# A change to a kernel

A Trainium2 kernel in raw Bass. Each change is traced through the code before it is run; then its result is given, and at the end why.

## The inputs

From the reference program:

~~~python
kernel_name = 'mk_decoder_postln_d2_seqx_r4_c6d460'
~~~

The reference program's inputs, by name, type and shape:

~~~text
x: float32 [4, 512, 512]
ctx_1024: float32 [4, 512, 256]
L0_attn_q_w: float32 [512, 512]
L0_attn_q_b: float32 [512]
L0_attn_k_w: float32 [512, 512]
L0_attn_k_b: float32 [512]
L0_attn_v_w: float32 [512, 512]
L0_attn_v_b: float32 [512]
L0_attn_o_w: float32 [512, 512]
L0_attn_o_b: float32 [512]
L0_xattn_in_proj_w: float32 [512, 256]
L0_xattn_conv_w: float32 [512, 1, 4]
L0_xattn_conv_b: float32 [512]
L0_xattn_x_proj_w: float32 [48, 512]
L0_xattn_dt_proj_w: float32 [512, 16]
L0_xattn_dt_proj_b: float32 [512]
L0_xattn_A_log: float32 [512, 16]
L0_xattn_D: float32 [512]
L0_ffn_w_fc: float32 [1280, 512]
L0_ffn_w_proj: float32 [512, 1280]
L1_attn_weight_qkv: float32 [768, 512]
L1_attn_weight_proj: float32 [512, 512]
L1_xattn_Wq: float32 [512, 2048]
L1_xattn_Wk: float32 [256, 2048]
L1_xattn_Wv: float32 [256, 2048]
L1_xattn_Wo: float32 [2048, 512]
L1_xattn_gq: float32 [128]
L1_xattn_gk: float32 [128]
L1_ffn_lut: float32 [16]
L1_ffn_gate_idx: int32 [1376, 512]
L1_ffn_up_idx: int32 [1376, 512]
L1_ffn_down_idx: int32 [512, 1376]
~~~

## The kernel

This version passes the check below. Parts that the changes do not touch are left out, as marked.

~~~python
from contextlib import ExitStack
import numpy as np
import concourse.bass as bass
from concourse import mybir
F32 = mybir.dt.float32
F32R = mybir.dt.float32r
I32 = mybir.dt.int32
U32 = mybir.dt.uint32
ALU = mybir.AluOpType
ACT = mybir.ActivationFunctionType
AX = mybir.AxisListType
P = 128
B, S, D = 4, 512, 512
KD = D // P
NT = S // P
# ... lines 16 to 19 left out
DI, NST, DTR, KW = 512, 16, 16, 4
KI = DI // P
F0 = 1280
KF0 = F0 // P
KVH, QPK = 4, 4
# ... lines 25 to 40 left out
START = 1
STORED0 = 16
def after(c, per, k):
    return c * per + k
def tiles(n, size=P):
    return [(k, k * size, min(size, n - k * size)) for k in range((n + size - 1) // size)]
class Space:
    def __init__(self, nc, at):
        self.nc, self.at = nc, at
    def __call__(self, name, shape, dt=F32):
        t = self.nc.alloc_sbuf_tensor_at(name, shape, dt, offset=self.at)
        size = 4
        for n in shape[1:]:
            size *= n
        self.at += (size + 31) // 32 * 32
        return t
def build(nc, io, stages=5):
# ... lines 58 to 61 left out
    with ExitStack() as ctx:
        sems = []
        def sem(name):
            sems.append(ctx.enter_context(nc.semaphore(name)))
            return sems[-1]
        bank = [ctx.enter_context(nc.psum_tensor(f"bank{i}", [P, 512], F32)) for i in range(8)]
# ... lines 68 to 73 left out
        xc = sb("xc", [P, 2, NT, D])
# ... lines 75 to 86 left out
        x_loaded = [sem("x_loaded0"), sem("x_loaded1")]
        ln_sum = sem("ln_sum")
# ... lines 89 to 93 left out
        stored = sem("stored")
        a_full = sem("a_full")
        a_done = sem("a_done")
        v_full = sem("v_full")
        stage_loaded = [sem(f"stage_loaded{n}") for n in range(5)]
# ... lines 99 to 118 left out
        PER_A = [28, 4 + KF0, 16, len(TILES4), 4 + KF1]
        RING = [2, 4, 4, 3, 4]
        PER_V = [16, 4, 4, 4 * XH + 4, KF1 + 4]
        PER_T = [8, 4, 4, 4, 4]
        A0, V0, T0 = ([sum(per[:n]) * B for n in range(6)] for per in (PER_A, PER_V, PER_T))
        L0 = [16 * n for n in (16, 2, 2, 5, 2)]
        def x_count(n, i):
            return 16 * (n * B // 2 + i + 1)
        def hold(eng):
            eng.sem_inc(passed, 1)
        def ln_first(dve, T, k, free, psum, x, scalar=None):
            dve.wait_ge(ln_out, START + free)
            if scalar is None:
                dve.tensor_tensor(rsum[:, k, :], psum, x, ALU.add).then_inc(ln_sum, 1)
            else:
                dve.scalar_tensor_tensor(rsum[:, k, :], psum, scalar, x, ALU.mult, ALU.add)\
                    .then_inc(ln_sum, 1)
            dve.wait_ge(ln_sum, START + T + 1)
# ... lines 137 to 140 left out
        def ln_pool(pool, T, k):
            pool.wait_ge(ln_moments, START + T + 1)
            hold(pool)
            pool.tensor_scalar(rstd[:, k, 1:2], mv[:, k, 1:2], LN_EPS, None, ALU.add).then_inc(ln_eps, 1)
            pool.wait_ge(ln_eps, START + T + 1)
            pool.tensor_tensor(rstd[:, k, 0:1], rstd[:, k, 1:2], mhalf[:, 0:1], ALU.pow).then_inc(ln_rstd, 1)
        def ln_last(dve, T, k, dst):
            dve.wait_ge(ln_rstd, START + T + 1)
            dve.tensor_scalar(dst, rsum[:, k, :], mv[:, k, 0:1], rstd[:, k, 0:1],
                              ALU.subtract, ALU.mult).then_inc(ln_out, 1)
# ... lines 151 to 188 left out
        rz_ready = sem("rz_ready"); attn_ready = sem("attn_ready")
        dA_ready = sem("dA_ready"); dBu_ready = sem("dBu_ready")
        scanned = sem("scanned"); hC_ready = sem("hC_ready"); y_added = sem("y_added")
        silu_ready = sem("silu_ready"); y_sum = sem("y_sum"); y_gated = sem("y_gated")
        NU = (NST // 2) * KI
        NW = NST
        def unit_of(U):
            w, e = U // 2, U % 2
            return w, w % (NST // 2), 2 * (w // (NST // 2)) + e, e
        s2 = Space(nc, shared_end)
        w1 = s2("w1", [P, KD, F0]); w2 = s2("w2", [P, KF0, D])
        q2 = s2("q2", [P, KF0, D], F32R)
        s3w_at = s2.at
        s3w = Space(nc, s3w_at)
        q1 = s2("q1", [P, KD, F0], F32R)
        am = s2("am", [P, 2, 4])
        tneg = Space(nc, s2.at)("tneg", [P, KD * F0])
        wabs = Space(nc, s2.at)("wabs", [P, KD * F0])
        hr = s2("hr", [P, 2, S]); h2 = s2("h2", [P, 2, S])
        x_hi = s2("x_hi", [P, KD, S], F32R); x_lo = s2("x_lo", [P, KD, S], F32R)
        s2h = Space(nc, shared_end)
        h_hi = s2h("h_hi", [P, KF0, S], F32R); h_lo = s2h("h_lo", [P, KF0, S], F32R)
        abs_sum = sem("abs_sum"); abs_all = sem("abs_all"); thr_set = sem("thr_set")
        tern_n = sem("tern_n"); tern = sem("tern")
        x_split = sem("x_split"); h2_ready = sem("h2_ready"); h_rounded = sem("h_rounded"); h_ready = sem("h_ready")
        s3 = Space(nc, shared_end)
        wqkv = s3w("wqkv", [P, KD, QKV]); wpr = s3w("wpr", [P, KD, D])
        qkv = s3("qkv", [P, B, QKV])
        prod = s3("prod", [P, 2, KVH, QPK, HD])
        pv = s3("pv", [P, 2, KVH, QPK, HD])
        sc = s3("sc", [P, B * H0, B])
        smax = s3("smax", [P, B * H0]); ssum = s3("ssum", [P, B * H0])
        at3 = s3("at3", [P, B, D])
        at3T = s3("at3T", [P, KD, S])
        sce = s3("sce", [P, B * H0, B])
        pr_ready = sem("pr_ready"); sc_ready = sem("sc_ready")
        sm_max = sem("sm_max"); sm_sub = sem("sm_sub"); sm_exp = sem("sm_exp"); sm_sum = sem("sm_sum"); sm_one = sem("sm_one")
        p3_ready = sem("p3_ready"); at_first = sem("at_first"); pv_ready = sem("pv_ready"); at_added = sem("at_added")
        PAIRS = B * (B + 1) // 2
# ... lines 228 to 232 left out
        s4 = Space(nc, shared_end)
        oT = s4("oT", [P, XH, S]); woh = s4("woh", [P, 2, D])
        oT_end = s4.at
        s5w = Space(nc, oT_end)
# ... lines 237 to 244 left out
        early_at = s4.at
        ctx4 = s4("ctx4", [P, KC, S]); g2 = s4("g2", [P, 4]); lut = s4("lut_sb", [P, LUT])
        s4w = Space(nc, SBUF_END - 4 * (KD + 2 * KC) * XI)
# ... lines 248 to 254 left out
        s5 = Space(nc, shared_end)
        wg_lo = Space(nc, s5w.at)("wg_lo", [P, KD, F1], F32R); wg = s5w("wg", [P, KD, F1])
        wu_lo = Space(nc, s5w.at)("wu_lo", [P, KD, F1], F32R); wu = s5w("wu", [P, KD, F1])
        wdn_lo = Space(nc, s5w.at)("wdn_lo", [P, KF1, D], F32R); wdn = s5w("wdn", [P, KF1, D])
        wg_hi = s5w("wg_hi", [P, KD, F1], F32R); wu_hi = s5w("wu_hi", [P, KD, F1], F32R)
        wdn_hi = s5w("wdn_hi", [P, KF1, D], F32R)
        y_hi = Space(nc, xT_at)("y_hi", [P, KD, S], F32R); y_lo = s5("y_lo", [P, KD, S], F32R)
# ... lines 262 to 279 left out
        def rows_of(t, c):
# ... lines 281 to 284 left out
        def _(sp):
            def load_chunk(n, c, p, view):
                if n in (1, 4):
                    sp.wait_ge(stored, STORED0 + 16 * (n - 1) * B + 16 * (c + 1))
                sp.wait_ge(ln_sum, START + T0[n] + after(c, PER_T[n], -PER_T[n]))
                sp.dma_start(xc[:, p, :, :], view(kept[n - 1], c)).then_inc(x_loaded[p], 16)
            def weights(n, dst, src):
                sp.dma_start(dst[:], src.rearrange("(k p) n -> p k n", p=P)).then_inc(stage_loaded[n], 16)
            def simple_stage(n, view):
                with sp.Fori(0, B // 2) as i:
                    for p in range(2):
                        load_chunk(n, 2 * i + p, p, view)
            for dst, name in ((ident, "c_ident"), (blockmask, "c_block"), (hmask, "c_hmask")):
                sp.dma_start(dst[:], io[name]).then_inc(consts_in, 16)
            def load_x(c, p, src):
                sp.dma_start(xc[:, p, :, :], src[bass.ds(c, 1), :, :].rearrange("a (t p) d -> p (a t) d", p=P))\
                    .then_inc(x_loaded[p], 16)
            for dst, name in ((w_in, "w_in"), (wq, "wq"), (w_xp, "w_xp"), (wk, "wk"), (wv, "wv"), (wo, "wo")):
                sp.dma_start(dst[:], io[name].rearrange("(k p) n -> p k n", p=P)).then_inc(stage_loaded[0], 16)
            sp.dma_start(w_dt[:], io["w_dt"]).then_inc(stage_loaded[0], 16)
            for dst, name in ((qb, "q_b"), (cb, "conv_b"), (dtb, "dt_b"), (Dc, "D")):
                sp.dma_start(dst[:], io[name]).then_inc(stage_loaded[0], 16)
            for n, name in enumerate(("k_b", "v_b", "o_b")):
                sp.dma_start(rows[:, n, :], io[name].rearrange("(a d) -> a d", a=1)).then_inc(stage_loaded[0], 16)
            sp.dma_start(cw[:], io["conv_w"].rearrange("(k p) n -> p k n", p=P)).then_inc(stage_loaded[0], 16)
            sp.dma_start(A[:], io["A_log"].rearrange("(k p) n -> p k n", p=P)).then_inc(stage_loaded[0], 16)
            with sp.Fori(0, B // 2) as i:
                for p in range(2):
                    c = 2 * i + p
                    sp.wait_ge(conv_done, START + after(c, KI, 0))
                    load_x(c, p, x_in)
                    sp.dma_start(ctxT[:, :, :], io["ctxT"][bass.ds(c, 1), :, :].rearrange("a (k p) s -> p (a k) s", p=P))\
                        .then_inc(ctx_loaded, 16)
                    sp.wait_ge(xdbl_copied, START + c + 1)
                    sp.dma_start(bc_dram[bass.ds(c, 1), :, :, :].rearrange("a e n s -> (a e n) s"),
                                 xdbl[DTR:DTR + 2 * NST, :]).then_inc(xdbl_stored, 16)
                    sp.wait_ge(xdbl_stored, START + 16 * (c + 1))
                    hold(sp)
                    for w in range(NW):
                        q = w % (NST // 2)
                        sp.wait_ge(hC_ready, START + after(c, NU, max(0, 2 * (w - 1))))
                        sp.dma_start(Bb[:, w % 2, :, :], bc_dram[bass.ds(c, 1), 0, 2 * q:2 * q + 2, :]
                                     .rearrange("a n s -> (a n) s").partition_broadcast(P)).then_inc(b_loaded[w % 2], 16)
# ... lines 328 to 335 stand in the diff
                weights(3, wxq, io["Wq"]); weights(3, wxk, io["Wk"]); weights(3, wxv, io["Wv"])
            if stages >= 4:
                for n, name in enumerate(("gq", "gk")):
                    sp.dma_start(g2[:, n:n + 1], io[name]).then_inc(stage_loaded[3], 16)
                sp.dma_start(lut[:, :], io["lut"].partition_broadcast(P)).then_inc(lut_in, 16)
                def store_unit(c, hh):
                    sp.dma_start(w_dram.rearrange("(u p n) -> u p n", p=P, n=UL)[bass.ds(c * XH + hh, 1), :, :]
                                 .rearrange("a p n -> p (a n)"), val[:, 0, :]).then_inc(w_out, 16)
                def load_wo(c, hh):
                    sp.wait_ge(wo_used, START + after(c, XH - 1, max(0, hh - 1)))
                    sp.dma_start(woh[:, hh % 2, :], io["Wo"][hh * P:(hh + 1) * P, :]).then_inc(wo_loaded[hh % 2], 16)
                for c in range(B):
                    for p in (c % 2,):
                        sp.dma_start(ctx4[:, :, :], io["ctxT"][bass.ds(c, 1), :, :].rearrange("a (k p) s -> p (a k) s", p=P))\
                            .then_inc(ctx4_loaded, 16)
                        sp.wait_ge(stored, STORED0 + 48 * B)
                        load_chunk(3, c, p, rows_of)
                        for hh in range(XH):
                            sp.wait_ge(lut_step, START + after(c, 19 * XH, 19 * hh))
                            sp.dma_start(idx[:, :], io["idx"][bass.ds(c * XH + hh, 1), :, :].rearrange("a p n -> p (a n)"))\
# ... lines 356 to 358 left out
                        if c == B - 1 and stages >= 5:
                            load_chunk(4, 0, 0, rows_of)
                        for hh in range(2):
                            load_wo(c, hh)
                        sp.wait_ge(lut_step, START + after(c, 19 * XH, 19 * XH))
# ... lines 364 to 366 left out
            if stages >= 5:
                for c in range(1, B):
                    load_chunk(4, c, c % 2, rows_of)
            sp.wait_ge(stored, STORED0 + 16 * B * stages)
        @block.tensor
        def _(pe):
            def group(dst, pairs, inc=None):
                for k, (l, r) in enumerate(pairs):
                    m = pe.matmul(dst, l, r, start=(k == 0), stop=(k == len(pairs) - 1))
                if inc is not None:
                    m.then_inc(inc, 1)
            def a_bank(n, c, k):
                pe.wait_ge(a_done, START + A0[n] + after(c, PER_A[n], max(0, k + 1 - RING[n])))
                return bank[k % RING[n]]
            def a_ready(n, c, k):
                pe.wait_ge(a_done, START + A0[n] + after(c, PER_A[n], k + 1))
            def turn(n, c, k0, src, loaded, count):
                pe.wait_ge(loaded, START + count)
                for k in range(KD):
                    d = a_bank(n, c, k0 + k)
                    for t in range(NT):
                        m = pe.transpose(d[:, t * P:(t + 1) * P], src[:, t, k * P:(k + 1) * P], ident[:, :])
                    m.then_inc(a_full, 1)
            pe.wait_ge(consts_in, START + 48)
            pe.wait_ge(stored, STORED0)
            pe.wait_ge(ones_set, START + 1)
            pe.wait_ge(stage_loaded[0], START + L0[0])
            with pe.Fori(0, B // 2) as i:
                for p in range(2):
# ... lines 396 to 412 left out
                    pe.wait_ge(ln_sum, START + after(c, 8, 0))
# ... lines 414 to 418 left out
                    def keys_values(g):
                        pe.wait_ge(a_done, START + after(c, PER_A[0], 24))
# ... lines 421 to 430 left out
                    def attend(g):
                        pe.wait_ge(attn_ready, START + after(c, 4, max(0, g - 1)))
                        group(bank[2 + g % 2][:, :], [(kvb[:, g, :], qp[:, g, :])], v_full)
                    def project_out(t):
                        pe.wait_ge(attn_ready, START + after(c, 4, 4))
                        pe.wait_ge(ln_sum, START + after(c, 8, max(0, t - 1)))
                        group(bank[2 + t % 2][:, :], [(attnT[:, k, t * P:(t + 1) * P], wo[:, k, :]) for k in range(KD)]
                              + [(ones[0:1, :], rows[0:1, 2, :])], v_full)
# ... lines 439 to 441 left out
                    for U in range(NU):
# ... lines 443 to 467 left out
                        if U in (25, 27):
                            project_out((U - 21) // 2)
                        w, q, et, e = unit_of(U)
                        if q == 0 and et >= 2:
                            pe.wait_ge(y_sum, START + after(c, KI, e + 1))
                        pe.wait_ge(hC_ready, START + after(c, NU, U + 1))
                        pe.matmul(bank[4 + e][:, :], ident[:, :], h[:, U % HR, 0, :], start=(q == 0), stop=False)
                        pe.matmul(bank[4 + e][:, :], ident[:, :], h[:, U % HR, 1, :], start=False, stop=(q == NST // 2 - 1))\
                            .then_inc(y_added, 1)
                    pe.wait_ge(y_gated, START + after(c, KI, KI))
                    for t in range(NT):
                        pe.wait_ge(ln_sum, START + after(c, 8, 4 + max(0, t - 1)))
                        for k in range(KI):
# ... lines 481 to 501 stand in the diff
                    for p in range(2):
                        c = 2 * i + p
                        turn(2, c, 0, xc[:, p], x_loaded[p], x_count(2, i))
                        a_ready(2, c, 3)
                        for b in range(B):
                            for n in range(2):
                                d = a_bank(2, c, 4 + 2 * b + n)
                                group(d[:, 0:QKV // 2], [(xT[:, k, b * P:(b + 1) * P], wqkv[:, k, n * QKV // 2:(n + 1) * QKV // 2])
                                                         for k in range(KD)], a_full)
                        pe.wait_ge(ln_sum, START + T0[2] + after(c, 4, 0))
                        for b in range(B):
                            pe.wait_ge(at_first, START + after(c, B, b + 1))
                            pe.wait_ge(at_added, START + after(c, ADDS, adds_to(b + 1)))
                            d = a_bank(2, c, 12 + b)
                            for k in range(KD):
                                m = pe.transpose(d[:, k * P:(k + 1) * P], at3[:, b, k * P:(k + 1) * P], ident[:, :])
                            m.then_inc(a_full, 1)
                            a_ready(2, c, 12 + b)
                            group(bank[4 + b][:, :], [(at3T[:, k, b * P:(b + 1) * P], wpr[:, k, :]) for k in range(KD)], v_full)
            if stages >= 4:
                pe.wait_ge(stage_loaded[3], START + L0[3])
                def turn5(c):
                    pe.wait_ge(x_loaded[c % 2], START + x_count(4, c // 2))
                    for k in range(KD):
                        for t in range(NT):
                            m = pe.transpose(bank[k][:, t * P:(t + 1) * P], xc[:, c % 2, t, k * P:(k + 1) * P], ident[:, :])
                        m.then_inc(a_full, 1)
                for c in range(B):
                    for i, p in ((c // 2, c % 2),):
                        def bank4(*name):
                            k = TILES4[name]
                            pe.wait_ge(a_done, START + A0[3] + after(c, PER_A[3], max(0, k - 2)))
# ... lines 534 to 536 left out
                        def keys(g):
                            for t in range(NT):
                                d = bank4("k", g, t)
                                group(d[:, :], [(ctx4[:, k, t * P:(t + 1) * P], wxk[:, k, g * 512:(g + 1) * 512]) for k in range(KC)], a_full)
                        def values(g):
                            for t in range(NT):
                                d = bank4("v", g, t)
                                group(d[:, :], [(ctx4[:, k, t * P:(t + 1) * P], wxv[:, k, g * 512:(g + 1) * 512]) for k in range(KC)], a_full)
                        def queries(hh):
                            d = bank4("q", hh)
                            group(d[:, :], [(wxq[:, k, hh * P:(hh + 1) * P], xT[:, k, :]) for k in range(KD)], a_full)
                        def turn_keys(hh):
# ... lines 549 to 552 left out
                            m.then_inc(a_full, 1)
# ... lines 554 to 564 left out
                        def turn_weights(hh):
                            pe.wait_ge(p_ready, START + after(c, 4 * XH, 4 * hh + 4))
                            for k in range(NT):
# ... lines 568 to 570 left out
                                m.then_inc(a_full, 1)
# ... lines 572 to 578 left out
                        pe.wait_ge(x_loaded[p], START + x_count(3, i))
                        for k in range(KD):
# ... lines 581 to 583 left out
                            m.then_inc(a_full, 1)
# ... lines 585 to 605 left out
                        pe.wait_ge(ln_sum, START + T0[3] + after(c, 4, 0))
# ... lines 607 to 609 left out
                        for hh in range(XH):
                            pe.wait_ge(wo_loaded[hh % 2], START + 16 * after(c, XH // 2, hh // 2 + 1))
                            for t in range(NT):
                                m = pe.matmul(bank[4 + t][:, :], oT[:, hh, t * P:(t + 1) * P], woh[:, hh % 2, :],
                                              start=(hh == 0), stop=(hh == XH - 1))
                                if hh == XH - 1:
                                    m.then_inc(v_full, 1)
                                elif t == NT - 1:
                                    m.then_inc(wo_used, 1)
            if stages >= 5:
                def three(c, dst, w_hi, w_lo, f0, fw, inc):
                    for k in range(KD):
                        pe.wait_ge(a_done, START + A0[4] + after(c, PER_A[4], k + 1))
# ... lines 623 to 628 left out
                def gate_up(c, f, f0, fw):
# ... lines 630 to 632 left out
                    if f >= 2:
                        pe.wait_ge(a_done, START + A0[4] + after(c, PER_A[4], 4 + f - 1))
# ... lines 635 to 639 left out
                def down(c, f, fw):
# ... lines 641 to 643 left out
                    for t in range(NT):
                        if f == 0:
                            pe.wait_ge(ln_sum, START + T0[4] + after(c, 4, t + 1 - 4))
# ... lines 647 to 650 left out
                        if f == KF1 - 1:
                            m.then_inc(v_full, 1)
                    if f < KF1 - 1:
                        m.then_inc(down_used, 1)
                for c in range(B):
# ... lines 656 to 659 left out
                    if c + 1 < B:
                        pe.wait_ge(a_done, START + A0[4] + after(c, PER_A[4], PER_A[4]))
# ... lines 662 to 665 left out
        def _(act):
            def filled(n, c, k):
                act.wait_ge(a_full, START + A0[n] + after(c, PER_A[n], k + 1))
                return bank[k % RING[n]]
            def bring(dst, src, **more):
                act.activation(dst, src, ACT.Copy, **more).then_inc(a_done, 1)
            act.wait_ge(stage_loaded[0], START + L0[0])
# ... lines 673 to 675 left out
            with act.Fori(0, B // 2) as i:
                for p in range(2):
# ... lines 678 to 682 left out
                    act.wait_ge(ln_sum, START + after(c, 8, 0))
                    for k in range(KD):
                        d = filled(0, c, 4 + k)
                        bring(xT[:, k, :], d[:, :])
                    def exp_relu(j, k, bias, minus):
                        d = filled(0, c, k)
# ... lines 689 to 692 left out
                        act.activation(er[:, j % 2, 0, :], er[:, j % 2, 0, :], ACT.Exp, scale=-1.0).then_inc(a_done, 1)
# ... lines 694 to 703 left out
                    for et in range(KI):
                        d = filled(0, c, 12 + et)
                        act.activation(dt[:, et, :], d[:, :], ACT.Relu, bias=dtb[:, et:et + 1])
                        act.activation(e_t[:, et, :], d[:, :], ACT.Abs, bias=dtb[:, et:et + 1]).then_inc(a_done, 1)
                    for et in range(KI):
                        act.wait_ge(a_done, START + A0[0] + after(c, PER_A[0], 12 + et + 1))
# ... lines 710 to 713 left out
                    for U in range(NU):
# ... lines 715 to 717 left out
                        for n in range(2):
                            act.wait_ge(scanned, START + after(c, 2 * NU, max(0, 2 * U + n - 1)))
                            act.activation(bank[6 + n][:, :], dt[:, et, :], ACT.Exp,
                                           scale=A[:, et, 2 * q + n:2 * q + n + 1]).then_inc(dA_ready, 1)
                        if U in (0, 1, 3, 4):
                            j = U - U // 3
                            exp_relu(KD + j, 16 + j, 0.0, 0.0)
                        if U in (6, 7, 9, 10):
                            t = (U - 6) // 3 * 2 + U % 3
                            d = filled(0, c, 20 + t)
                            bring(va[:, t, :, 0:P], d[:, :].rearrange("p (g e) -> p g e", g=4))
                        if U in (21, 22):
                            act.wait_ge(qk_ready, START + after(c, 8, 8))
                            for g in (2 * U - 42, 2 * U - 41):
                                d = filled(0, c, 24 + g)
                                bring(er[:, g // 2, g % 2, :], d[:, :])
                    for et in range(KI):
# ... lines 735 to 753 stand in the diff
                        for f in range(KF0):
                            d = filled(1, c, 4 + f)
                            act.wait_ge(h2_ready, START + after(c, KF0, max(0, f - 1)))
                            act.activation(hr[:, f % 2, :], d[:, :], ACT.Relu, scale=am[:, 1, 0:1]).then_inc(a_done, 1)
# ... lines 758 to 763 stand in the diff
                    act.dma_start(dst[:], io[name].rearrange("(k p) n -> p k n", p=P)).then_inc(stage_loaded[2], 16)
                act.wait_ge(stage_loaded[2], START + L0[2])
                with act.Fori(0, B // 2) as i:
                    for p in range(2):
                        c = 2 * i + p
                        for k in range(KD):
                            d = filled(2, c, k)
                            bring(xT[:, k, :], d[:, :])
                        def projected(b):
                            for n in range(2):
                                d = filled(2, c, 4 + 2 * b + n)
                                bring(qkv[:, b, n * QKV // 2:(n + 1) * QKV // 2], d[:, 0:QKV // 2])
# ... lines 776 to 779 left out
                        def turned(b):
                            d = filled(2, c, 12 + b)
                            bring(at3T[:, :, b * P:(b + 1) * P], d[:, :].rearrange("p (k s) -> p k s", k=KD))
                        act.wait_ge(at_first, START + after(c, B, 0))
                        act.wait_ge(at_added, START + after(c, ADDS, 0))
                        act.wait_ge(ln_sum, START + T0[2] + after(c, 4, 0))
# ... lines 786 to 797 left out
            if stages >= 4:
                act.wait_ge(stage_loaded[3], START + L0[3])
                for c in range(B):
                    for p in (c % 2,):
                        def got(*name):
                            k = TILES4[name]
                            act.wait_ge(a_full, START + A0[3] + after(c, PER_A[3], k + 1))
                            return bank[k % 3][:, :]
                        def keys(g):
                            act.wait_ge(k_scaled, START + after(c, 16, 4 * g))
                            for t in range(NT):
                                bring(kt4[:, t, :], got("k", g, t))
# ... lines 810 to 819 left out
                        def exps(hh):
                            for t in range(NT):
                                act.wait_ge(nmax_ready, START + after(c, 4 * XH, 4 * hh + t + 1))
                                act.activation(p4[:, t, :], bank[4 + t][:, :], ACT.Exp, bias=sm4[:, 4 + t:5 + t],
                                               scale=rq[:, hh % 2, 1, t:t + 1], accum_out=sm4[:, 8 + t:9 + t]).then_inc(p_exp, 1)
# ... lines 825 to 845 left out
            if stages >= 5:
                act.wait_ge(a_done, START + A0[4])
# ... lines 848 to 856 left out
                def y_turned(c):
                    for k in range(KD):
                        act.wait_ge(a_full, START + A0[4] + after(c, PER_A[4], k + 1))
# ... lines 860 to 872 left out
                for c in range(B):
                    for f, f0, fw in tiles(F1):
                        act.wait_ge(a_full, START + A0[4] + after(c, PER_A[4], 4 + f + 1))
                        act.wait_ge(h5_ready, START + after(c, KF1, max(0, f - 1)))
                        act.activation(sg[0:fw, f % 2, :], bank[f % 2][0:fw, :], ACT.Silu).then_inc(a_done, 1)
# ... lines 878 to 887 left out
                        elif c:
                            act.wait_ge(v_full, START + V0[4] + after(c, PER_V[4], 0))
# ... lines 890 to 893 left out
        def _(dve):
            def norms(n, c, psum_of, x_of, dst_of, k0, v0, scalar=None, between=()):
                def first(t):
                    dve.wait_ge(v_full, START + V0[n] + after(c, PER_V[n], v0 + t + 1))
# ... lines 898 to 915 left out
            with dve.Fori(0, B // 2) as i:
                for p in range(2):
                    c = 2 * i + p
                    for et in range(KI):
                        cv = h[:, et // 2, et % 2, :]
                        dve.wait_ge(a_done, START + A0[0] + after(c, PER_A[0], et + 1))
                        dve.wait_ge(y_added, START + after(c, NU, 0))
# ... lines 923 to 928 left out
                    def elu(j):
                        dve.wait_ge(a_done, START + A0[0] + after(c, PER_A[0], (8 if j < KD else 12) + j + 1))
                        dst = qp[:, j, :] if j < KD else kp[:, j - KD, :]
                        dve.tensor_tensor(dst, er[:, j % 2, 0, :], er[:, j % 2, 1, :], ALU.add).then_inc(qk_ready, 1)
                    for j in range(KD):
                        elu(j)
                    for et in range(KI):
                        dve.wait_ge(sp_e, START + after(c, KI, et + 1))
                        dve.tensor_scalar(rest_of(et), e_t[:, et, :], 1.0, -1.0, ALU.add, ALU.add).then_inc(sp_d, 1)
# ... lines 938 to 940 left out
                    for et in range(KI):
                        dve.wait_ge(sp_l, START + after(c, KI, et + 1))
                        dve.wait_ge(sp_s, START + after(c, KI, et + 1))
                        dve.tensor_tensor(du[:, et, :], du[:, et, :], rest_of(et), ALU.add).then_inc(sp_a, 1)
                        dve.wait_ge(sp_a, START + after(c, KI, et + 1))
                        dve.tensor_tensor(dt[:, et, :], dt[:, et, :], du[:, et, :], ALU.add).then_inc(dt_ready, 1)
                    def unit(U):
                        w, q, et, e = unit_of(U)
                        s = U % HR
                        dve.wait_ge(dBu_ready, START + after(c, NU, U + 1))
                        for n in range(2):
                            dve.wait_ge(dA_ready, START + after(c, 2 * NU, 2 * U + n + 1))
                            dve.tensor_tensor_scan(h[:, s, n, :], bank[6 + n][:, :], h[:, s, n, :], 0.0,
                                                   ALU.mult, ALU.add).then_inc(scanned, 1)
                        if e == 0:
                            dve.wait_ge(b_loaded[w % 2], START + after(c, 32 * NW // 2, 32 * (w // 2 + 1)))
                        dve.wait_ge(scanned, START + after(c, 2 * NU, 2 * U + 2))
                        dve.tensor_tensor(h[:, s, :, :], h[:, s, :, :], Cb[:, w % 2, :, :], ALU.mult).then_inc(hC_ready, 1)
                    def y_total(et):
                        dve.wait_ge(y_added, START + after(c, NU, (et // 2 + 1) * NU // 2 - 1 + et % 2))
                        dve.scalar_tensor_tensor(yacc[:, et, :], u[:, et, :], Dc[:, et:et + 1], bank[4 + et % 2][:, :],
                                                 ALU.mult, ALU.add).then_inc(y_sum, 1)
                    for U in range(NU):
                        unit(U)
                        if U in (NU // 2 - 1, NU // 2):
                            y_total(U - NU // 2 + 1)
                        if U in (0, 1, 3, 4):
                            elu(KD + U - U // 3)
                        if U in (13, 15):
                            for g in (U - 13, U - 12):
                                b = bank[2 + g % 2]
                                dve.wait_ge(v_full, START + after(c, PER_V[0], g + 1))
                                dve.tensor_tensor(kvb[:, g, :], b[:, 0:P], blockmask[:, :], ALU.mult).then_inc(kv_ready, 1)
                                dve.tensor_scalar(ksb[:, g, :], hmask[:, g, :], b[:, P:P + 1], None, ALU.mult).then_inc(kv_ready, 1)
                        if U == 17:
                            dve.wait_ge(z_full, START + c + 1)
                            dve.tensor_scalar(zr[:, :], bank[2][0:H0, :], 1e-6, None, ALU.add).then_inc(z_eps, 1)
                            dve.wait_ge(z_eps, START + c + 1)
                            dve.reciprocal(zr[:, :], zr[:, :]).then_inc(z_ready, 1)
                        if U in (20, 22):
                            for g in (U - 20, U - 19):
                                dve.wait_ge(v_full, START + after(c, PER_V[0], 4 + g + 1))
                                dve.wait_ge(a_done, START + A0[0] + after(c, PER_A[0], 24 + g + 1))
                                dve.tensor_tensor(attnT[:, g, :], bank[2 + g % 2][:, :], er[:, g // 2, g % 2, :], ALU.mult)\
                                    .then_inc(attn_ready, 1)
                        if U in (26, 28, 30):
                            t = (U - 26) // 2
                            dve.wait_ge(stored, STORED0 + 16 * c)
                            ln_last(dve, after(c, 8, t), t % 2, x1[:, t, :])
                        if U in (24, 26, 28, 30):
                            t = (U - 24) // 2
                            dve.wait_ge(v_full, START + after(c, PER_V[0], 8 + t + 1))
                            ln_first(dve, after(c, 8, t), t % 2, after(c, 8, max(0, t - 1)), bank[2 + t % 2][:, :], xc[:, p, t, :])
                    ln_last(dve, after(c, 8, 3), 1, x1[:, 3, :])
                    for et in (2, 3):
                        y_total(et)
                    for et in range(KI):
                        dve.wait_ge(y_sum, START + after(c, KI, et + 1))
                        dve.wait_ge(silu_ready, START + after(c, KI, et + 1))
# ... lines 1000 to 1008 stand in the diff
                dve.tensor_scalar(am[:, 1, 2:4], am[:, 1, 0:2], 0.7, None, ALU.mult).then_inc(thr_set, 1)
                dve.wait_ge(thr_set, START + 2)
                dve.tensor_scalar(am[:, 0, 2:4], am[:, 1, 2:4], -1.0, None, ALU.mult).then_inc(thr_set, 1)
                dve.wait_ge(thr_set, START + 3)
                for n, w, q in ((0, w1, q1), (1, w2, q2)):
                    wf = w[:, :, :].rearrange("p k n -> p (k n)")
                    dve.wait_ge(abs_sum, START + 2)
# ... lines 1016 to 1029 stand in the diff
                        for f in range(KF0):
                            dve.wait_ge(a_done, START + A0[1] + after(c, PER_A[1], 4 + f + 1))
                            dve.wait_ge(h_ready, START + after(c, KF0, max(0, f - 1)))
                            dve.tensor_tensor(h2[:, f % 2, :], hr[:, f % 2, :], hr[:, f % 2, :], ALU.mult).then_inc(h2_ready, 1)
# ... lines 1034 to 1039 stand in the diff
            if stages >= 3:
                dve.wait_ge(stage_loaded[2], START + L0[2])
                with dve.Fori(0, B // 2) as i:
                    for p in range(2):
                        c = 2 * i + p
                        def scores(b):
                            s = sc[:, b * H0:(b + 1) * H0, 0:b + 1]
                            dve.wait_ge(sm_sub, START + after(c, B, 0))
                            for a in range(b + 1):
                                n = pairs_to(b) + a
                                dve.wait_ge(pr_ready, START + after(c, PAIRS, n + 1))
                                dve.tensor_reduce(s[:, :, a], prod[:, n % 2, :, :, :].rearrange("p g r d -> p (g r) d"),
                                                  AX.X, ALU.add).then_inc(sc_ready, 1)
                            m = smax[:, b * H0:(b + 1) * H0]
                            dve.wait_ge(sc_ready, START + after(c, PAIRS, pairs_to(b + 1)))
                            dve.tensor_reduce(m, s, AX.X, ALU.max).then_inc(sm_max, 1)
# ... lines 1056 to 1058 left out
                            dve.tensor_tensor(sce[:, b * H0:(b + 1) * H0, 0:b + 1], s,
                                              m.rearrange("p (n a) -> p n a", a=1).to_broadcast([P, H0, b + 1]),
                                              ALU.subtract).then_inc(sm_sub, 1)
                        def attend(b):
                            s, r = sce[:, b * H0:(b + 1) * H0, 0:b + 1], ssum[:, b * H0:(b + 1) * H0]
                            dve.wait_ge(sm_exp, START + after(c, B, b + 1))
                            dve.tensor_reduce(r, s, AX.X, ALU.add).then_inc(sm_sum, 1)
# ... lines 1066 to 1070 left out
                            dve.wait_ge(a_done, START + A0[2] + after(c, PER_A[2], 0))
                            dve.wait_ge(p3_ready, START + after(c, B, b + 1))
                            dst = at3[:, b, :].rearrange("p (g r d) -> p g r d", g=KVH, r=QPK)
                            dve.tensor_tensor(dst, weight(b, 0), part(0, (QPK + 1) * HD, 1).to_broadcast([P, KVH, QPK, HD]), ALU.mult)\
                                .then_inc(at_first, 1)
                            dve.wait_ge(at_first, START + after(c, B, b + 1))
                            for a in range(1, b + 1):
# ... lines 1078 to 1080 left out
                                dve.tensor_tensor(dst, dst, pv[:, n % 2, :, :, :], ALU.add).then_inc(at_added, 1)
# ... lines 1082 to 1088 left out
                        dve.wait_ge(stored, STORED0 + 32 * B + 16 * c)
                        norms(2, c, lambda t: bank[4 + t][:, :], lambda t: xc[:, p, t, :], lambda t: xo[:, t, :], 0, 0,
                              between=[lambda: attend(3)])
            if stages >= 4:
                dve.wait_ge(stage_loaded[3], START + L0[3])
# ... lines 1094 to 1119 left out
                def split_weights():
                    for k in range(KD):
                        dve.wait_ge(w_rounded, START + k + 1)
                        dve.tensor_tensor(wg_lo[:, k, :], wg[:, k, :], wg_hi[:, k, :], ALU.subtract).then_inc(gate_split, 1)
                    for k in range(KD):
                        dve.wait_ge(w_rounded, START + KD + k + 1)
                        dve.tensor_tensor(wu_lo[:, k, :], wu[:, k, :], wu_hi[:, k, :], ALU.subtract).then_inc(up_split, 1)
                def y_rest(c):
                    for k in range(KD):
                        dve.wait_ge(a_done, START + A0[4] + after(c, PER_A[4], k + 1))
                        dve.tensor_tensor(y_lo[:, k, :], bank[k][:, :], y_hi[:, k, :], ALU.subtract).then_inc(y_split, 1)
                for c in range(B):
                    for p in (c % 2,):
                        def key_norms(g):
                            for t in range(NT):
                                n = 4 * g + t
                                dve.wait_ge(a_done, START + A0[3] + after(c, PER_A[3], TILES4["k", g, t] + 1))
                                dve.wait_ge(k_sum, START + after(c, 16, max(0, n - 1)))
                                dve.wait_ge(ln_out, START + T0[3] + after(c, 4, 0))
# ... lines 1139 to 1143 left out
                            dve.tensor_scalar(kss[:, :, :], kss[:, :, :], 1.0 / XD, LN_EPS, ALU.mult, ALU.add).then_inc(k_mean, 1)
# ... lines 1145 to 1150 left out
                        def query_mean(hh):
                            dve.wait_ge(rq_full, START + after(c, XH, hh + 1))
                            dve.wait_ge(p_exp, START + after(c, 4 * XH, max(0, 4 * hh - 4)))
                            dve.tensor_scalar(rq[:, hh % 2, 0, :], bank[3][:, 0:4], 1.0 / XD, LN_EPS, ALU.mult, ALU.add).then_inc(rq_raw, 1)
# ... lines 1155 to 1157 left out
                        for hh in range(XH):
                            for t in range(NT):
                                n = 4 * hh + t
                                dve.wait_ge(v_full, START + V0[3] + after(c, PER_V[3], n + 1))
                                dve.tensor_reduce(sm4[:, t:t + 1], bank[4 + t][:, :], AX.X, ALU.max).then_inc(max_ready, 1)
# ... lines 1163 to 1180 left out
                        if c == B - 1 and stages >= 5:
                            split_weights()
                            dve.wait_ge(v_full, START + V0[4])
                            y_rest(0)
                        dve.wait_ge(stored, STORED0 + 48 * B + 16 * c)
                        norms(3, c, lambda t: bank[4 + t][:, :], lambda t: xc[:, p, t, :], lambda t: xo[:, t, :], 0, 4 * XH)
            if stages >= 5:
                for c in range(B):
                    for p in (c % 2,):
                        for f, f0, fw in tiles(F1):
                            dve.wait_ge(a_done, START + A0[4] + after(c, PER_A[4], 4 + f + 1))
                            dve.wait_ge(v_full, START + V0[4] + after(c, PER_V[4], f + 1))
# ... lines 1193 to 1202 left out
                        dve.wait_ge(stored, STORED0 + 64 * B + 16 * c)
                        norms(4, c, lambda t: bank[4 + t][:, :], lambda t: xc[:, p, t, :], lambda t: xo[:, t, :], 0, KF1)
        @block.gpsimd
        def _(pool):
            def store_chunk(n, c):
                view = places_of if n == 2 else rows_of
                pool.wait_ge(ln_out, START + T0[n] + after(c, PER_T[n], PER_T[n]))
                pool.dma_start(view(kept[n] if n + 1 < stages else out, c), xo[:, :, :]).then_inc(stored, 16)
# ... lines 1211 to 1213 left out
            pool.dma_start(hexp[:, :], io["c_hexp"]).then_inc(stored, 16)
            pool.wait_ge(ones_set, START + 1)
            with pool.Fori(0, B // 2) as i:
                for p in range(2):
# ... lines 1218 to 1222 left out
                    def input_of(U):
# ... lines 1224 to 1228 left out
                        pool.wait_ge(y_added, START + after(c, NU, max(0, U - HR + 1)))
# ... lines 1230 to 1241 left out
            for n in range(1, min(stages, 5)):
                with pool.Fori(0, B // 2) as i:
                    for p in range(2):
                        c = 2 * i + p
                        if n == 2:
                            def scores_of(b):
                                for a in range(b + 1):
                                    m = pairs_to(b) + a
                                    if a == 0:
                                        pool.wait_ge(a_done, START + A0[2] + after(c, PER_A[2], 4 + 2 * b + 2))
# ... lines 1252 to 1286 left out
def kernel(**inp):
# ... lines 1288 to 1314 left out
    io = {k: nc.dram_tensor(f"in_{k}", v.shape, mybir.dt.from_np(v.dtype), kind="ExternalInput").ap() for k, v in host.items()}
    io["out"] = nc.dram_tensor("out_x", [B, S, D], F32, kind="ExternalOutput").ap()
# ... lines 1317 to 1319 left out
~~~

## The check

Each version is built for the chip and then run in the instruction-level simulator with its race detector on. The run must end, and the outputs must be finite and agree with the reference within bounds. A version can fail by a data race, a semaphore race, a deadlock, NaN or inf, wrong values, a read of memory that it has not written, or a refusal by the build. The simulator fills memory that was never written with NaN and refuses most reads of bytes that still belong to an earlier tile. The race detector takes semaphore waits and drains, with what follows from them, as order. Queue order serves between TensorE's matmuls and transposes, except in the row-tile case below; on another engine it does not order a compute instruction's write after an earlier compute instruction's read, whatever the distance. It also counts as data races, when nothing orders them, two engines on one PSUM bank and 32-partition quadrant, reads included; two matmuls from different row tiles of one tiling mode into one bank and quadrant; and two Pool instructions in which different Q7 cores both read or both write the same 16 partitions, the cores being counted from each operand's start partition. A wait on an engine's compute instruction covers its earlier compute instructions. Most reads of SBUF or PSUM bytes last written under another tensor's name are refused, padding included.

## Change 1, to the kernel above

~~~diff
--- before.py
+++ after.py
@@ -328,8 +328,12 @@
                         sp.dma_start(Cb[:, w % 2, :, :], bc_dram[bass.ds(c, 1), 1, 2 * q:2 * q + 2, :]
                                      .rearrange("a n s -> (a n) s").partition_broadcast(P)).then_inc(b_loaded[w % 2], 16)
             if stages >= 2:
-                sp.wait_ge(stored, STORED0 + 16 * B)
-                simple_stage(1, rows_of)
+                sp.wait_ge(a_full, START + A0[0] + after(B - 1, PER_A[0], 24))
+                weights(1, w1, io["w_fc"])
+                sp.wait_ge(ln_sum, START + after(B, 8, -4))
+                weights(1, w2, io["w_proj"])
+                for c in range(B):
+                    load_chunk(1, c, c % 2, rows_of)
             if stages >= 3:
                 sp.wait_ge(stored, STORED0 + 32 * B)
                 simple_stage(2, places_of)
@@ -481,21 +485,34 @@
                             m = pe.transpose(bank[2 + t % 2][:, k * P:(k + 1) * P], yacc[:, k, t * P:(t + 1) * P], ident[:, :])
                         m.then_inc(v_full, 1)
             if stages >= 2:
+                def turn1(c):
+                    turn(1, c, 0, xc[:, c % 2], x_loaded[c % 2], x_count(1, c // 2))
+                def inner(c):
+                    pe.wait_ge(x_split, START + after(c, KD, KD))
+                    for f in range(KF0):
+                        d = a_bank(1, c, 4 + f)
+                        group(d[:, :], [(q1[:, k, f * P:(f + 1) * P], x[:, k, :]) for k in range(KD) for x in (x_hi, x_lo)], a_full)
+                def down1(c):
+                    for t in range(NT):
+                        pe.wait_ge(ln_sum, START + T0[1] + after(c, 4, t + 1 - 4))
+                        for f in range(KF0):
+                            if t == 0:
+                                pe.wait_ge(h_ready, START + after(c, KF0, f + 1))
+                            pe.matmul(bank[4 + t][:, :], h_hi[:, f, t * P:(t + 1) * P], q2[:, f, :], start=(f == 0), stop=False)
+                            m = pe.matmul(bank[4 + t][:, :], h_lo[:, f, t * P:(t + 1) * P], q2[:, f, :], start=False, stop=(f == KF0 - 1))
+                        m.then_inc(v_full, 1)
+                pe.wait_ge(ln_sum, START + T0[1])
+                turn1(0)
                 pe.wait_ge(abs_sum, START + 2)
                 group(bank[6][:, 0:2], [(ones[:, :], am[:, 0, 0:2])], abs_all)
-                pe.wait_ge(tern, START + 2)
-                with pe.Fori(0, B // 2) as i:
-                    for p in range(2):
-                        c = 2 * i + p
-                        turn(1, c, 0, xc[:, p], x_loaded[p], x_count(1, i))
-                        pe.wait_ge(x_split, START + after(c, KD, KD))
-                        for f in range(KF0):
-                            d = a_bank(1, c, 4 + f)
-                            group(d[:, :], [(q1[:, k, f * P:(f + 1) * P], x[:, k, :]) for k in range(KD) for x in (x_hi, x_lo)], a_full)
-                        pe.wait_ge(h_ready, START + after(c, KF0, KF0))
-                        pe.wait_ge(ln_sum, START + T0[1] + after(c, 4, 0))
-                        for t in range(NT):
-                            group(bank[4 + t][:, :], [(h[:, f, t * P:(t + 1) * P], q2[:, f, :]) for f in range(KF0) for h in (h_hi, h_lo)], v_full)
+                pe.wait_ge(tern, START + 1)
+                for c in range(B):
+                    inner(c)
+                    if c + 1 < B:
+                        turn1(c + 1)
+                    if c == 0:
+                        pe.wait_ge(tern, START + 2)
+                    down1(c)
             if stages >= 3:
                 pe.wait_ge(stage_loaded[2], START + L0[2])
                 with pe.Fori(0, B // 2) as i:
@@ -735,19 +752,22 @@
                         act.wait_ge(ln_out, START + after(c, 8, 4))
                         act.activation(xT[:, et, :], x1[:, et, :], ACT.Silu).then_inc(silu_ready, 1)
             if stages >= 2:
-                act.wait_ge(ln_sum, START + after(B, 8, -4))
-                for dst, name in ((w1, "w_fc"), (w2, "w_proj")):
-                    act.dma_start(dst[:], io[name].rearrange("(k p) n -> p k n", p=P)).then_inc(stage_loaded[1], 16)
+                act.wait_ge(y_added, START + after(B, NU, 0))
+                act.wait_ge(stage_loaded[1], START + 16)
+                act.activation(wabs[:, :], w1[:, :, :].rearrange("p k n -> p (k n)"), ACT.Abs, accum_out=am[:, 0, 0:1])\
+                    .then_inc(abs_sum, 1)
+                act.wait_ge(abs_sum, START + 1)
                 act.wait_ge(stage_loaded[1], START + L0[1])
-                act.wait_ge(y_added, START + after(B, NU, 0))
                 act.activation(wabs[:, :], w2[:, :, :].rearrange("p k n -> p (k n)"), ACT.Abs, accum_out=am[:, 0, 1:2])\
                     .then_inc(abs_sum, 1)
-                with act.Fori(0, B // 2) as i:
-                    for p in range(2):
-                        c = 2 * i + p
-                        for k in range(KD):
-                            d = filled(1, c, k)
-                            bring(x_hi[:, k, :], d[:, :])
+                def x_rounded(c):
+                    for k in range(KD):
+                        d = filled(1, c, k)
+                        bring(x_hi[:, k, :], d[:, :])
+                act.wait_ge(abs_sum, START + 2)
+                x_rounded(0)
+                for c in range(B):
+                    for p in (c % 2,):
                         def rounded(f):
                             act.wait_ge(h2_ready, START + after(c, KF0, f + 1))
                             act.activation(h_hi[:, f, :], h2[:, f % 2, :], ACT.Copy).then_inc(h_rounded, 1)
@@ -758,6 +778,8 @@
                             if f:
                                 rounded(f - 1)
                         rounded(KF0 - 1)
+                        if c + 1 < B:
+                            x_rounded(c + 1)
             if stages >= 3:
                 act.wait_ge(a_full, START + A0[2])
                 for dst, name in ((wqkv, "wqkv"), (wpr, "wpr")):
@@ -1000,9 +1022,10 @@
                         dve.tensor_tensor(yacc[:, et, :], yacc[:, et, :], xT[:, et, :], ALU.mult).then_inc(y_gated, 1)
                     norms(0, c, lambda t: bank[2 + t % 2][:, :], lambda t: x1[:, t, :], lambda t: xo[:, t, :], 4, 12)
             if stages >= 2:
-                dve.wait_ge(stage_loaded[1], START + L0[1])
-                dve.tensor_reduce(am[:, 0, 0:1], w1[:, :, :].rearrange("p k n -> p (k n)"), AX.X, ALU.add,
-                                  apply_absolute_value=True).then_inc(abs_sum, 1)
+                def x_rest(c):
+                    for k in range(KD):
+                        dve.wait_ge(a_done, START + A0[1] + after(c, PER_A[1], k + 1))
+                        dve.tensor_tensor(x_lo[:, k, :], bank[k][:, :], x_hi[:, k, :], ALU.subtract).then_inc(x_split, 1)
                 dve.wait_ge(abs_all, START + 1)
                 dve.tensor_scalar(am[:, 1, 0:2], bank[6][:, 0:2], 1.0 / (D * F0), 1e-5, ALU.mult, ALU.max).then_inc(thr_set, 1)
                 dve.wait_ge(thr_set, START + 1)
@@ -1016,14 +1039,12 @@
                     dve.wait_ge(tern, START + n)
                     dve.tensor_scalar(tneg[:, :], wf, am[:, 0, 2 + n:3 + n], None, ALU.is_lt).then_inc(tern_n, 1)
                     dve.wait_ge(tern_n, START + n + 1)
+                    if n == 0:
+                        x_rest(0)
                     dve.scalar_tensor_tensor(q[:, :, :].rearrange("p k n -> p (k n)"), wf, am[:, 1, 2 + n:3 + n], tneg[:, :],
                                              ALU.is_gt, ALU.subtract).then_inc(tern, 1)
-                with dve.Fori(0, B // 2) as i:
-                    for p in range(2):
-                        c = 2 * i + p
-                        for k in range(KD):
-                            dve.wait_ge(a_done, START + A0[1] + after(c, PER_A[1], k + 1))
-                            dve.tensor_tensor(x_lo[:, k, :], bank[k][:, :], x_hi[:, k, :], ALU.subtract).then_inc(x_split, 1)
+                for c in range(B):
+                    for p in (c % 2,):
                         def rest(f):
                             dve.wait_ge(h_rounded, START + after(c, KF0, f + 1))
                             dve.tensor_tensor(h_lo[:, f, :], h2[:, f % 2, :], h_hi[:, f, :], ALU.subtract).then_inc(h_ready, 1)
@@ -1034,6 +1055,8 @@
                             if f:
                                 rest(f - 1)
                         rest(KF0 - 1)
+                        if c + 1 < B:
+                            x_rest(c + 1)
                         dve.wait_ge(stored, STORED0 + 16 * B + 16 * c)
                         norms(1, c, lambda t: bank[4 + t][:, :], lambda t: xc[:, p, t, :], lambda t: xo[:, t, :], 0, 0,
                               scalar=am[:, 1, 1:2])
~~~

### Trace

1. Hunks in order.
   - SP: the `w1` and `w2` loads move from ACT to SP, still on `stage_loaded[1]`. `w1` waits for `a_full` and `w2` for `ln_sum`. The stage 1 chunk loads become a static loop.
   - PE: `turn1`, `inner` and `down1` are new. `turn1(0)` now runs before any `tern` wait, and `tern` is split into 1 and 2.
   - ACT: the |w1| sum moves here, with `wabs`, `am[:, 0, 0:1]` and `abs_sum`. `x_rounded(0)` follows `abs_sum` 2, and later chunks are rounded at the end of the previous one.
   - DVE: its |w1| reduction goes. `x_rest(0)` is placed between the `tneg` write and the q1 product. `x_rest(c + 1)` follows `rest(KF0 - 1)`.

2. SP chunk loads. For c=0, `load_chunk(1, 0, 0)` waits for `stored` STORED0+16 and `ln_sum` START+32-4 = START+28. For c=1 it waits for `stored` STORED0+32 and `ln_sum` START+32. For c=3 it waits for `stored` STORED0+64 and `ln_sum` START+40. At START+28, chunk 3's attention sums are done and `xc[:, 0]` was last used by chunk 2. For c=3, `xc[:, 1]` was last read by stage 1 chunk 1's four sums, which end at START+40. These loads close.

3. SP weight loads. `w1` waits for `a_full` START+3*28+24 = START+108, and `w2` for `ln_sum` START+28. The stage 0 layout under those bytes is in left-out lines, so the early landing of `w1` cannot be judged.

4. Can the partial wait on `stage_loaded[1]` tell the two loads apart? SP issues `w1` with +16, waits only on `ln_sum`, then issues `w2` with +16 on the same semaphore. Neither DVE's sums nor PE's work waits for `w1` to land, so nothing orders the `w1` completion before the `w2` issue. ACT then does `act.wait_ge(stage_loaded[1], START + 16)` and reads `w1`. The count starts at START. `w1` complete gives START+16, `w2` complete alone also gives START+16, and so does a mix of engine increments from both.

5. Does anything ACT waited for earlier close this? `act.wait_ge(y_added, START + after(B, NU, 0))` covers PE's 4*32 = 128 unit sums. That chain passes through scans and B/C loads, none of which waits on `stage_loaded[1]`. The Trainium skill's page on DMA says two transfers on one queue are not ordered in completion. It also says that two in flight on one semaphore can satisfy a lower threshold before the first has landed, and asks for one semaphore per in-flight slot. The old code waited only for L0[1] = 32, the total, which needs both. In the new code that total wait comes after the |w1| read. The START+16 wait is therefore one that different increments can meet, and it is a semaphore race.

6. Neighbouring waits on DMA counts for comparison. `b_loaded[w % 2]` takes two loads but is awaited in steps of 32. `wo_loaded` is split by parity, and `lut_in` is separate from `stage_loaded[3]`. These printed waits take whole groups; the new one takes half of an unordered group.

7. PE and banks. RING[1] = 4, so `turn1(0)` writes banks 0 to 3 after `ln_sum` START+32, when stage 0's sums from banks 2 and 3 are done. The total product goes to bank 6, whose last scan is covered through `y_added`. `turn1(1)` waits for `a_done` at START+A0[1]+14, so all of chunk 0's relus are out. Does `x_rounded(1)` overwrite `x_hi` before `inner(0)` has read it? `turn1(1)` comes after `inner(0)` on PE, and ACT waits for its `a_full`, so this closes.

8. `down1`. For t=0 it waits for `h_ready` f+1 and `ln_sum` START+32+4c-3; for t=3 it waits for START+32+4c. For c=1, t=0, bank 4 needs START+33, the first sum of chunk 0. The next `rounded` for chunk 1 needs `a_full` from `inner(1)`, which is behind `down1(0)` on PE. No cycle shows.

9. SBUF addresses in stage 1. `w1`, `w2`, `q2` and `q1` are 20,480 B each, then comes `am`. Call the next address E. `tneg` and `wabs` both start at E and cover E to E+20480. `hr` is E to E+4096, `h2` to E+8192, `x_hi` to E+16384 and `x_lo` to E+24576. So `tneg` covers all of `x_hi` and k=0,1 of `x_lo`.

10. Is `x_hi` for chunk 0 kept apart from `tneg`? ACT writes it after `abs_sum` START+2, which covers `wabs`. DVE writes `tneg` for n=0 after `abs_all` and `thr_set`. Those descend from `abs_sum` 2 but not from ACT's copies, and ACT does not wait for DVE. The two writes are unordered. The old code closed this with `pe.wait_ge(tern, START + 2)` before the turn, which is gone.

11. The same overlap continues. `x_rest(0)` writes `x_lo[:, 0]` and `x_lo[:, 1]` over `tneg` just before the q1 product reads it. The n=1 `tneg` write then lands on `x_hi` while `inner(0)`, released by `tern` START+1, reads it. This second fault is certain too, but its first access comes after the |w1| and |w2| sums.

12. `h_hi` lies on `w1` and `h_lo` on `w2`. `h_hi` is written after `inner(0)`, hence after q1 exists. `h_lo` is written by DVE in `rest`, which needs `h_rounded`, whose chain passes DVE's `h2` after the q2 product was issued. That product's completion is covered through DVE's `h2_ready` increment. This pair is ordered. The ACT `Abs` with `accum_out` is the form the w2 sum already has, so it is legal.

13. Weighing. Two faults stand. The earlier is the START+16 wait, met by either of two unordered weight loads before the first stage 1 computation. The later is the `tneg` overlap with `x_hi` and `x_lo`, a data race that follows once both sums are done. The forecast is a failure reported as a semaphore race on `stage_loaded[1]`, with a data race as the alternative should that wait go unreported.

Verdict before the run: it fails with a semaphore race (chance of passing: 2 in 100).

### Result

The version failed with a semaphore race.

~~~text
SemaphoreRace: Activation (I-10847) waits for semaphore $116 stage_loaded1 >= 17, which can be met by SP (I-528) (incremented it to 17) and also by SP (I-530) (incremented it to 33): on hardware the wait may pass after either.
~~~

## Trying a fix

Step 4 found it: SP I-528 and I-530 are the `w1` and `w2` loads, and 17 is `START + 16`. The repair must order their increments. An SP wait before `w2` does so without another semaphore. `tneg` is also moved off the bytes of steps 10 and 11.

~~~diff
--- before.py
+++ after.py
@@ -203,5 +203,5 @@
         q1 = s2("q1", [P, KD, F0], F32R)
         am = s2("am", [P, 2, 4])
-        tneg = Space(nc, s2.at)("tneg", [P, KD * F0])
+        tneg = [Space(nc, at)(f"tneg{n}", [P, KD * F0]) for n, at in ((0, s3w_at - 4 * KF0 * D), (1, shared_end))]
         wabs = Space(nc, s2.at)("wabs", [P, KD * F0])
         hr = s2("hr", [P, 2, S]); h2 = s2("h2", [P, 2, S])
@@ -332,4 +332,5 @@
                 weights(1, w1, io["w_fc"])
                 sp.wait_ge(ln_sum, START + after(B, 8, -4))
+                sp.wait_ge(stage_loaded[1], START + 16)
                 weights(1, w2, io["w_proj"])
                 for c in range(B):
@@ -1038,9 +1039,9 @@
                     dve.wait_ge(abs_sum, START + 2)
                     dve.wait_ge(tern, START + n)
-                    dve.tensor_scalar(tneg[:, :], wf, am[:, 0, 2 + n:3 + n], None, ALU.is_lt).then_inc(tern_n, 1)
+                    dve.tensor_scalar(tneg[n][:, :], wf, am[:, 0, 2 + n:3 + n], None, ALU.is_lt).then_inc(tern_n, 1)
                     dve.wait_ge(tern_n, START + n + 1)
                     if n == 0:
                         x_rest(0)
-                    dve.scalar_tensor_tensor(q[:, :, :].rearrange("p k n -> p (k n)"), wf, am[:, 1, 2 + n:3 + n], tneg[:, :],
+                    dve.scalar_tensor_tensor(q[:, :, :].rearrange("p k n -> p (k n)"), wf, am[:, 1, 2 + n:3 + n], tneg[n][:, :],
                                              ALU.is_gt, ALU.subtract).then_inc(tern, 1)
                 for c in range(B):
~~~

The `w2` increment now follows the `w1` increment, so 17 has one source. `tneg[0]` borrows the 20,480 bytes of unwritten `q2`, and `tneg[1]` those of `w1`; the wait for `tern` orders each reuse, and `h_hi` comes after `h2_ready`. No space is added. The remaining risk is the early `w1` load over a stage 0 layout that is left out, which weighs against an otherwise likely pass. Chance of passing: 79 in 100.

The patched version passed the check.

The run confirms the patch as a whole under the check; it was not run on a chip. It cures both faults: `w2` adds its 16 only after `w1` has landed, and `tneg` no longer shares bytes with `x_hi` or `x_lo`. It gives up any overlap of the two weight transfers. Ordering the increments was not the only repair, as "must" above suggests: a semaphore of its own for each load, or a wait for the total before the |w1| sum, would also remove the semaphore race. No run tested the move of `tneg` alone. No other printed place shows the same slip.

## Why change 1 failed

The deciding rule comes from the message and the Trainium skill's DMA page: two DMAs in flight on one semaphore can fill a threshold before the first has landed, which was observed on trn2. A chip could therefore sum |w1| over bytes not yet loaded and set a wrong scale and threshold. Before the change, DVE, which then summed |w1|, and ACT each waited for `L0[1]`, the total of both loads, so their completion order did not matter.

The trace in hindsight. The forecast was right. Steps 4 and 5 decided it.

Step 12 is false in "`h_hi` is written after `inner(0)`". `rounded(f - 1)` runs inside ACT's f loop, and with `RING[1]` = 4 the f=9 product waits for `START + A0[1] + 10`, the relu of f=5, which ACT issues after `rounded(3)`. The overlay on `w1` is instead ordered because `inner(0)` starts after `tern` START+1.

The second fault, steps 9 to 11, recounts correctly, but no result shows it. The patched version lacks it, since its two `tneg` tensors lie on `q2` before `q2` is written and on `w1` after its last read. Step 3 rested on left-out layout lines; the passing run shows no race from the early `w1` load.

To carry over. When a wait counts only part of the DMAs on one semaphore, check that each DMA it does not count is issued after that wait or after the counted ones have landed, or that it has its own semaphore.
